# A change to a kernel

A Trainium2 kernel in raw Bass. Each change is traced through the code before it is run; then its result is given, and at the end why.

## The inputs

The reference program's inputs, by name, type and shape:

~~~text
x: float32 [16, 256, 128]
ctx_1024: float32 [16, 1601, 128]
L0_attn_Wqk: float32 [128, 256]
L0_attn_bqk: float32 [256]
L0_attn_Wv: float32 [128, 128]
L0_attn_bv: float32 [128]
L0_attn_Wn: float32 [128, 16]
L0_attn_bn: float32 [16]
L0_attn_Wo: float32 [128, 128]
L0_attn_bo: float32 [128]
L0_xattn_Wq: float32 [128, 128]
L0_xattn_Wk: float32 [128, 128]
L0_xattn_Wv: float32 [128, 128]
L0_xattn_Wo: float32 [128, 128]
L0_ffn_wqkv: float32 [2, 128, 1536]
L0_ffn_q_scale: float32 [2, 64]
L0_ffn_k_scale: float32 [2, 64]
L0_ffn_wo: float32 [2, 512, 128]
L0_ffn_ln_g: float32 [2, 128]
L0_ffn_ln_b: float32 [2, 128]
L0_ffn_w1: float32 [2, 128, 682]
L0_ffn_b1: float32 [2, 682]
L0_ffn_w2: float32 [2, 341, 128]
L0_ffn_b2: float32 [2, 128]
~~~

## The kernel

This version passes the check below. Parts that the changes do not touch are left out, as marked.

~~~python
from contextlib import ExitStack
import concourse.bass as bass
from concourse import mybir
from concourse.bass import ds
F32 = mybir.dt.float32
BF16 = mybir.dt.bfloat16
I32 = mybir.dt.int32
ALU = mybir.AluOpType
ACT = mybir.ActivationFunctionType
AX = mybir.AxisListType
P = 128
B, S, D = 16, 256, 128
T = B * S
H, HD = 16, 8
HG, HL = 4, 4
# ... lines 16 to 21 stand in the diff
KCH = CTXP // HG
VCH = [(0, 4), (4, 7), (7, 10), (10, 13)]
CH = 512
NCH = T // CH
FH, FD = 8, 64
INNER = FH * FD
WINDOW = 64
DEPTH = 2
HID = 341
HC = (HID + P - 1) // P
NEG = -3.0e38
PHASES = (1, 2, 3)
class Own:
    def __init__(self, eng, sem, per):
        self.eng, self.sem, self.per, self.base, self.n = eng, sem, per, 0, 0
    def turn(self, i):
        assert self.n in (0, self.per), (self.n, self.per)
        self.base, self.n = i * self.per, 0
    def step(self, ins):
        ins.then_inc(self.sem, 1)
        self.n += 1
        return self.n
    def wait(self, n=None):
        self.eng.wait_ge(self.sem, self.base + (self.n if n is None else n))
def layer_norm(nc, tag, norms, src, dst, loads=(), zeros=()):
    ones_mean, eps, pick, run = norms["ones_mean"], norms["eps"], norms["pick"], norms["runs"]
    norms["runs"] += 1
    base, NG, WARM = run * NCH, NCH // 4, 7
    mean_ready, centered, square_ready, var_ready, log_ready, guess_ready, newton, spread, normed = norms["sems"]
    with ExitStack() as ctx:
        sb = lambda name, shape, dt: ctx.enter_context(nc.sbuf_tensor(f"{tag}_{name}", shape, dt))
        ps = lambda name, shape: ctx.enter_context(nc.psum_tensor(f"{tag}_{name}", shape, F32))
        sem = lambda name: ctx.enter_context(nc.semaphore(f"{tag}_{name}"))
# ... lines 55 to 57 left out
        mean = [ps(f"mean{u}", [P, CH]) for u in range(3)]
        var = [ps(f"var{g}", [P, CH]) for g in range(NG)]
        wide = [ps(f"wide{u}", [P, CH]) for u in range(3)]
        early = sb("early", [P, 1], F32)
        at = [slice(n * CH, (n + 1) * CH) for n in range(NCH)]
        landed = sem("landed") if loads else None
        cleared = sem("cleared") if zeros else None
        block = ctx.enter_context(nc.Block())
        if loads:
            @block.sync
            def _(sp):
                for tile, dram in loads:
                    sp.dma_start(tile, dram).then_inc(landed, 16)
                sp.wait_ge(landed, 16 * len(loads))
        if zeros:
            @block.gpsimd
            def _(pool):
                for n, ap in enumerate(zeros):
                    pool.memset(ap, 0.0).then_inc(cleared, 1)
                    pool.wait_ge(cleared, n + 1)
        @block.tensor
        def _(pe):
# ... lines 80 to 90 left out
            for n in range(NCH - 4, NCH):
# ... lines 92 to 95 left out
            for n in range(NCH):
# ... lines 97 to 104 left out
        def _(dve):
            def refine(g):
                done = (run * NG + g) * 3
                dve.wait_ge(guess_ready, (run * NG + g) * 2 + 2)
                dve.scalar_tensor_tensor(rsquare[g][:, :], var[g][:, :], eps[:, 0:1], rsquare[g][:, :],
                                         ALU.add, ALU.mult).then_inc(newton, 1)
                dve.wait_ge(newton, done + 1)
                dve.tensor_scalar(rsquare[g][:, :], rsquare[g][:, :], -0.5, 1.5, ALU.mult, ALU.add).then_inc(newton, 1)
                dve.wait_ge(newton, done + 2)
                dve.tensor_tensor(rstd[g][:, :], rsquare[g][:, :], rstd[g][:, :], ALU.mult).then_inc(newton, 1)
            for n in range(NCH):
# ... lines 116 to 119 left out
            for n in range(NCH):
                dve.wait_ge(spread, base + n + 1)
                dve.tensor_tensor(dst[:, at[n]], wide[n % 3][:, :], dst[:, at[n]], ALU.mult).then_inc(normed, 1)
        @block.scalar
        def _(act):
            def log(g):
                act.wait_ge(var_ready, base + 4 * g + 4)
                act.activation(rstd[g][:, :], var[g][:, :], ACT.Ln, bias=eps[:, 0:1]).then_inc(log_ready, 1)
            act.activation(early[:, :], eps[:, :], ACT.Ln)
            for n in range(NCH):
                if n >= 4:
                    act.wait_ge(var_ready, base + n - 3)
                act.wait_ge(centered, base + n + 1)
                act.activation(square[n % 4][:, :], dst[:, at[n]], ACT.Square).then_inc(square_ready, 1)
            for g in range(NG):
                log(g)
            for g in range(NG):
                act.wait_ge(log_ready, run * NG + g + 1)
# ... lines 138 to 144 stand in the diff
        sem = lambda name: ctx.enter_context(nc.semaphore(f"r_{name}"))
        hc = [sb(f"hc{u}", [P, CH]) for u in range(2)]
        inv_n = [sb(f"inv_n{u}", [P, CH]) for u in range(2)]
        q32 = [sb(f"q32{u}", [P, CH]) for u in range(2)]
        k32 = [sb(f"k32{u}", [P, CH]) for u in range(2)]
        psq = [ps(f"psq{u}", [P, CH]) for u in range(2)]
        psk = [ps(f"psk{u}", [P, CH]) for u in range(2)]
        psn = [ps(f"psn{u}", [P, CH]) for u in range(2)]
        psv = [ps(f"psv{u}", [P, CH]) for u in range(2)]
        h_ready, projected, neg_bn = sem("h_ready"), sem("projected"), sem("neg_bn")
        n_exp, k_ready, hi_ready, mid_ready = sem("n_exp"), sem("k_ready"), sem("hi_ready"), sem("mid_ready")
# ... lines 156 to 183 stand in the diff
            act.wait_ge(neg_bn, 1)
            with act.Fori(0, NCH // 2) as i:
                for u in range(2):
                    n = 2 * i + u
                    at = ds(n * CH, CH)
                    act.wait_ge(projected, n + 1)
                    act.activation(inv_n[u][:, :], psn[u][:, :], ACT.Exp, bias=nbn[:, 0:1], scale=-1.0).then_inc(n_exp, 1)
                    act.activation(k32[u][:, :], psk[u][:, :], ACT.Identity, bias=w["bk"][:, 0:1]).then_inc(k_ready, 1)
                    act.wait_ge(k_ready, n + 1)
                    act.activation(kp[:, 0, at], k32[u][:, :], ACT.Copy).then_inc(hi_ready, 1)
                    act.wait_ge(q_ready, n + 1)
                    act.activation(qp[:, 0, at], q32[u][:, :], ACT.Copy).then_inc(hi_ready, 1)
                    act.wait_ge(rest, 2 * n + 1)
                    act.activation(kp[:, 1, at], k32[u][:, :], ACT.Copy).then_inc(mid_ready, 1)
                    act.wait_ge(rest, 2 * n + 2)
                    act.activation(qp[:, 1, at], q32[u][:, :], ACT.Copy).then_inc(mid_ready, 1)
        @block.vector
        def _(dve):
            with dve.Fori(0, NCH // 2) as i:
                for u in range(2):
                    n = 2 * i + u
                    at = ds(n * CH, CH)
                    dve.wait_ge(n_exp, n + 1)
                    dve.scalar_tensor_tensor(q32[u][:, :], psq[u][:, :], w["bq"][:, 0:1], inv_n[u][:, :],
                                             ALU.add, ALU.mult).then_inc(q_ready, 1)
                    dve.tensor_tensor(vtok[:, ds(n * (CH // P), CH // P), :],
                                      psv[u][:, :].rearrange("p (t n) -> p t n", n=P),
                                      w["bv"][:, :].unsqueeze(1).broadcast_to([P, CH // P, P]),
                                      ALU.add).then_inc(v_ready, 1)
                    for m, (x, parts) in enumerate(((k32[u], kp), (q32[u], qp))):
                        dve.wait_ge(hi_ready, 2 * n + m + 1)
                        dve.tensor_tensor(x[:, :], x[:, :], parts[:, 0, at], ALU.subtract).then_inc(rest, 1)
# ... lines 216 to 222 stand in the diff
        sem = lambda name: ctx.enter_context(nc.semaphore(f"a_{name}"))
# ... lines 224 to 338 stand in the diff
            r = (a * PARTS + b) * HD
            sp.dma_start(tiles["qx"][e][r:r + HD, :, :], tiles["qp"][64 * e:64 * e + 64, a, queries]).then_inc(stacked, 16)
            sp.dma_start(tiles["kx"][e][r:r + HD, :, :], tiles["kp"][64 * e:64 * e + 64, b, :]).then_inc(stacked, 16)
def cross_start(nc, zT, w, tiles):
    with ExitStack() as ctx:
        sb = lambda name, shape, dt=F32: ctx.enter_context(nc.sbuf_tensor(f"xq_{name}", shape, dt))
        ps = lambda name, shape: ctx.enter_context(nc.psum_tensor(f"xq_{name}", shape, F32))
        sem = lambda name: ctx.enter_context(nc.semaphore(f"xq_{name}"))
        qp, kp, cT, vnext = tiles["qp"], tiles["kp"], tiles["cT"], tiles["vnext"]
        rest = [sb(f"rest{u}", [P, CH]) for u in range(4)]
        psq = [ps(f"psq{u}", [P, CH]) for u in range(4)]
        psv = [ps(f"psv{c}", [P, CH]) for c in range(4)]
        projected, hi_ready, rest_ready = sem("projected"), sem("hi_ready"), sem("rest_ready")
        mid_ready, lo_ready, stacked = sem("mid_ready"), sem("lo_ready"), sem("stacked")
        v_projected, v_copied = sem("v_projected"), sem("v_copied")
        block = ctx.enter_context(nc.Block())
        def groups(eng, body):
            body(0, KCH, kp, lambda u: slice(u * KCH, (u + 1) * KCH))
            with eng.Fori(1, NCH // 4 + 1) as i:
                body(i, CH, qp, lambda u: ds((4 * (i - 1) + u) * CH, CH))
        @block.sync
        def _(sp):
            kx, qx = tiles["kx"][0], tiles["qx"][0]
            for b, ready in enumerate((hi_ready, mid_ready, lo_ready)):
                sp.wait_ge(ready, 4)
                for a in range(PARTS):
                    r = (a * PARTS + b) * HD
                    sp.dma_start(kx[r:r + HD, :, :], kp[0:64, b, :]).then_inc(stacked, 16)
            for a, ready in enumerate((hi_ready, mid_ready, lo_ready)):
                sp.wait_ge(ready, 5)
                for b in range(PARTS):
                    r = (a * PARTS + b) * HD
                    sp.dma_start(qx[r:r + HD, :, :], qp[0:64, a, 0:S]).then_inc(stacked, 16)
            sp.wait_ge(stacked, 2 * COMBOS * 16)
        @block.tensor
        def _(pe):
            for c in range(4):
                pe.matmul(psq[c][:, 0:KCH], w["wk"][:, :], cT[:, c * KCH:(c + 1) * KCH],
                          start=True, stop=True).then_inc(projected, 1)
            with pe.Fori(1, NCH // 4 + 1) as i:
                for u in range(4):
                    pe.wait_ge(rest_ready, 4 * (i - 1) + u + 1)
                    pe.matmul(psq[u][:, :], w["wq"][:, :], zT[:, ds((4 * (i - 1) + u) * CH, CH)],
                              start=True, stop=True).then_inc(projected, 1)
            for c, (a, b) in enumerate(VCH):
                for j in range(a, b):
                    ins = pe.matmul(psv[c][:, (j - a) * P:(j - a + 1) * P], cT[:, j * P:(j + 1) * P],
                                    w["wv"][:, :], start=True, stop=True)
                ins.then_inc(v_projected, 1)
        @block.scalar
        def _(act):
            def group(i, width, parts, at):
                for u in range(4):
                    act.wait_ge(projected, 4 * i + u + 1)
                    act.activation(parts[:, 0, at(u)], psq[u][:, 0:width], ACT.Copy).then_inc(hi_ready, 1)
                for u in range(4):
                    act.wait_ge(rest_ready, 4 * i + u + 1)
                    act.activation(parts[:, 1, at(u)], rest[u][:, 0:width], ACT.Copy).then_inc(mid_ready, 1)
            groups(act, group)
            for c, (a, b) in enumerate(VCH):
                act.wait_ge(v_projected, c + 1)
                act.activation(vnext[:, a:b, :], psv[c][:, 0:(b - a) * P].rearrange("p (t n) -> p t n", n=P),
                               ACT.Copy).then_inc(v_copied, 1)
        @block.vector
        def _(dve):
            def group(i, width, parts, at):
                for u in range(4):
                    dve.wait_ge(hi_ready, 4 * i + u + 1)
                    if not isinstance(i, int):
                        dve.wait_ge(lo_ready, 4 * (i - 1) + u + 1)
                    dve.tensor_tensor(rest[u][:, 0:width], psq[u][:, 0:width], parts[:, 0, at(u)],
                                      ALU.subtract).then_inc(rest_ready, 1)
                for u in range(4):
                    dve.wait_ge(mid_ready, 4 * i + u + 1)
                    dve.tensor_tensor(parts[:, 2, at(u)], rest[u][:, 0:width], parts[:, 1, at(u)],
                                      ALU.subtract).then_inc(lo_ready, 1)
            groups(dve, group)
def cross_attention(nc, xT, w, tiles, context):
# ... lines 417 to 422 left out
    with ExitStack() as ctx:
        sb = lambda name, shape, dt=F32: ctx.enter_context(nc.sbuf_tensor(f"x_{name}", shape, dt))
        ps = lambda name, shape: ctx.enter_context(nc.psum_tensor(f"x_{name}", shape, F32))
        sem = lambda name: ctx.enter_context(nc.semaphore(f"x_{name}"))
        cT, kx, qx, kp, vnext = (tiles[k] for k in ("cT", "kx", "qx", "kp", "vnext"))
# ... lines 428 to 430 left out
        oT = sb("oT", [P, S])
        pss = [ps(f"pss{r}", [P, HL, S]) for r in range(2)]
        acc = [ps(f"acc{r}", [P, CH]) for r in range(2)]
        psk = ps("psk", [P, CH])
        psv = ps("psv", [P, CH])
        c_landed, stacked = sem("c_landed"), [sem(f"stacked{e}") for e in range(2)]
        k_projected, k_cut, v_projected, v_copied, v_set = (
            sem("k_projected"), sem("k_cut"), sem("v_projected"), sem("v_copied"), sem("v_set"))
        scored, weighed, mixed, o_ready = sem("scored"), sem("weighed"), sem("mixed"), sem("o_ready")
        out_ready, added = sem("out_ready"), sem("added")
        block = ctx.enter_context(nc.Block())
        def turns(eng, body):
            body(0, 0)
            with eng.Fori(0, B // 2 - 1) as i:
                body(2 * i + 1, 1)
                body(2 * i + 2, 0)
            body(B - 1, 1, last=True)
        @block.sync
        def _(sp):
            def load(n):
                sp.dma_start(cT[:, :], context[ds(n, 1), :, :].rearrange("a p s -> (a p) s")).then_inc(c_landed, 16)
            def stack(n, e):
                stack_half(sp, e, tiles, ds(n * S, S), slice(0, CTXP), stacked[e])
            def turn(n, par, last=False):
                if not (isinstance(n, int) and n == 0):
                    sp.wait_ge(scored, n * UNITS)
                stack(n, 1)
                if not last:
                    sp.wait_ge(k_cut, (n + 1) * 4 * HG)
                    stack(n + 1, 0)
                    if not (isinstance(n, int) and n == B - 2):
                        sp.wait_ge(v_projected, (n + 1) * HG)
                        load(n + 2)
# ... lines 464 to 470 left out
        def _(pe):
            def project_keys(m, c):
                pe.wait_ge(c_landed, m * 16)
                if not (isinstance(m, int) and m == 1 and c == 0):
                    pe.wait_ge(k_cut, ((m - 1) * HG + c) * 4 - 2)
# ... lines 476 to 499 left out
            def mix(n, par, u):
                g, j = u // ST, u % ST
                if j == 0:
                    pe.wait_ge(v_set, n * HG + g + 1)
                if u == 0 and not (isinstance(n, int) and n < 2):
                    pe.wait_ge(o_ready, n - 1)
                pe.wait_ge(weighed, n * UNITS + u + 1)
                for h in range(HL):
                    ins = pe.matmul(acc[par][32 * h:32 * h + 32, 0:S], v[:, j, g, h, :],
                                    probs[u % NP][:, h, :], start=(u == 0), stop=(u == UNITS - 1))
                ins.then_inc(mixed, 1)
            def project_out(n):
                pe.wait_ge(o_ready, n + 1)
                pe.matmul(psv[:, 0:S], w["wo"][:, :], oT[:, :], start=True, stop=True).then_inc(out_ready, 1)
            def turn(n, par, last=False):
                first = isinstance(n, int) and n == 0
                for u in range(UNITS):
                    if u + 2 < UNITS:
                        score(n, u + 2)
                    elif not last:
                        score(n + 1, u + 2 - UNITS)
                    mix(n, par, u)
                    if u == WO_AT and not first:
                        project_out(n - 1)
                    if u in K_AT and not last:
                        project_keys(n + 1, K_AT[u])
                    if u in V_AT and not last:
                        project_values(n + 1, V_AT[u])
# ... lines 528 to 532 left out
        def _(act):
            def turn(n, par, last=False):
                for u in range(UNITS):
                    act.wait_ge(scored, n * UNITS + u + 1)
                    if not (isinstance(n, int) and n == 0 and u < NP):
                        act.wait_ge(mixed, n * UNITS + u - NP + 1)
                    act.activation(probs[u % NP][:, :, :], pss[u % 2][:, :, :], ACT.Sigmoid,
                                   scale=HD ** -0.5).then_inc(weighed, 1)
            turns(act, turn)
        @block.vector
        def _(dve):
# ... lines 544 to 569 left out
            def add(n):
                dve.wait_ge(out_ready, n + 1)
                at = ds(n * S, S)
                dve.tensor_tensor(xT[:, at], psv[:, 0:S], xT[:, at], ALU.add).then_inc(added, 1)
            def turn(n, par, last=False):
# ... lines 575 to 599 left out
def local_attention(nc, tag, zT, w):
# ... lines 601 to 605 left out
    with ExitStack() as ctx:
        sb = lambda name, shape, dt=F32: ctx.enter_context(nc.sbuf_tensor(f"{tag}_{name}", shape, dt))
        ps = lambda name, shape: ctx.enter_context(nc.psum_tensor(f"{tag}_{name}", shape, F32))
        sem = lambda name: ctx.enter_context(nc.semaphore(f"{tag}_{name}"))
# ... lines 610 to 625 left out
        oT = sb("oT", [P, FH // 2, S])
# ... lines 627 to 631 left out
        pso = ps("pso", [P, FH // 2, S])
        ready, shifted, qk_projected, squared = sem("ready"), sem("shifted"), sem("qk_projected"), sem("squared")
        v_projected, v_ready, summed, raw_ready = sem("v_projected"), sem("v_ready"), sem("summed"), sem("raw_ready")
# ... lines 635 to 638 left out
        turned, copied, valued, o_ready = sem("turned"), sem("copied"), sem("valued"), sem("o_ready")
        out_ready, added = sem("out_ready"), sem("added")
        block = ctx.enter_context(nc.Block())
# ... lines 642 to 646 left out
        def turns(eng, body):
            for n in range(-2, 2):
                body(n, n % 2)
            with eng.Fori(1, B // 2 - 1) as i:
                for u in range(2):
                    body(2 * i + u, u)
            for n in range(B - 2, B + 1):
                body(n, n % 2)
# ... lines 655 to 671 left out
        def _(pool):
# ... lines 673 to 685 left out
            def turn(n, u):
                for s in range(NSU):
                    if s == 3:
                        turn_halves(n + 2, 0)
                        join(n + 2, u, 0)
                    if s == 4:
                        turn_halves(n + 2, 1)
                        join(n + 2, u, 1)
# ... lines 694 to 696 left out
        def _(pe):
# ... lines 698 to 759 left out
            def project_out(n):
                if exists(n):
                    pe.wait_ge(o_ready, 2 * n + 2)
                    pe.wait_ge(v_ready, 2 * n + 4 if exists(n + 1) else 2 * B)
                    for p in range(FH // 2):
                        ins = pe.matmul(psvy[:, 0:S], w["wo"][:, p, :], oT[:, p, :], start=(p == 0), stop=(p == FH // 2 - 1))
                    ins.then_inc(out_ready, 1)
            def turn(n, u):
# ... lines 768 to 787 left out
        def _(dve):
# ... lines 789 to 858 left out
            def add(n):
                if exists(n):
                    dve.wait_ge(out_ready, n + 1)
                    at = ds(n * S, S)
                    dve.tensor_tensor(zT[:, at], psvy[:, 0:S], zT[:, at], ALU.add).then_inc(added, 1)
            def turn(n, u):
# ... lines 865 to 897 left out
        def _(act):
# ... lines 899 to 933 left out
            def copy_out(n, b):
                if exists(n):
                    act.wait_ge(valued, n * NSU + (4, 6)[b])
                    at_least(act, out_ready, n)
                    act.activation(oT[:, 2 * b:2 * b + 2, :], pso[:, 2 * b:2 * b + 2, :], ACT.Copy).then_inc(o_ready, 1)
            def turn(n, u):
# ... lines 940 to 958 left out
def shift_tokens(nc, tag, zT, hs):
    with ExitStack() as ctx:
        shifted = ctx.enter_context(nc.semaphore(f"{tag}_shifted"))
        block = ctx.enter_context(nc.Block())
        by_batch = lambda x: x[64:P, :].rearrange("p (b s) -> p b s", b=B)
        @block.vector
        def _(dve):
            dve.tensor_copy(hs[0:64, :], zT[0:64, :]).then_inc(shifted, 1)
            dve.tensor_copy(by_batch(hs)[:, :, 1:S], by_batch(zT)[:, :, 0:S - 1]).then_inc(shifted, 1)
            dve.memset(by_batch(hs)[:, :, 0:1], 0.0).then_inc(shifted, 1)
            dve.wait_ge(shifted, 3)
def gated_unit(nc, tag, zT, hs, w):
    with ExitStack() as ctx:
        sb = lambda name, shape, dt=F32: ctx.enter_context(nc.sbuf_tensor(f"{tag}_{name}", shape, dt))
        ps = lambda name, shape: ctx.enter_context(nc.psum_tensor(f"{tag}_{name}", shape, F32))
        sem = lambda name: ctx.enter_context(nc.semaphore(f"{tag}_{name}"))
        psa = [ps(f"psa{c}", [P, CH]) for c in range(HC)]
        psg = [ps(f"psg{c}", [P, CH]) for c in range(HC)]
        psy = ps("psy", [P, CH])
        gelu = [sb(f"gelu{c}", [P, CH]) for c in range(HC)]
        gated = [[sb(f"gated{u}{c}", [P, CH]) for c in range(HC)] for u in range(2)]
        affine, up, gelu_ready, gate_ready = sem("affine"), sem("up"), sem("gelu_ready"), sem("gate_ready")
        down, added = sem("down"), sem("added")
        block = ctx.enter_context(nc.Block())
        def chunks(eng, body):
            body(0, 0)
            with eng.Fori(0, NCH // 2 - 1) as i:
                for u in range(2):
                    body(2 * i + 1 + u, 1 - u)
            body(NCH - 1, 1)
        @block.tensor
        def _(pe):
# ... lines 991 to 997 left out
            def narrow(n, u):
                pe.wait_ge(gate_ready, HC * (n + 1))
                if not isinstance(n, int) or n > 0:
                    pe.wait_ge(added, n)
# ... lines 1002 to 1004 left out
            def chunk(n, u):
                widen(n, 0)
                if not isinstance(n, int) or n > 0:
                    narrow(n - 1, 1 - u)
                widen(n, 1)
                widen(n, 2)
# ... lines 1011 to 1015 left out
        def _(act):
            with act.Fori(0, NCH) as n:
                for c in range(HC):
                    act.wait_ge(up, HC * n + c + 1)
                    act.activation(gelu[c][:, :], psg[c][:, :], ACT.Gelu,
                                   bias=w["b1"][:, HC + c:HC + c + 1]).then_inc(gelu_ready, 1)
        @block.vector
        def _(dve):
            def add(n):
                dve.wait_ge(down, n + 1)
                at = ds(n * CH, CH)
                dve.scalar_tensor_tensor(zT[:, at], psy[:, :], w["b2"][:, 0:1], zT[:, at],
                                         ALU.add, ALU.add).then_inc(added, 1)
            def chunk(n, u):
                for c in range(HC):
                    dve.wait_ge(gelu_ready, HC * n + c + 1)
                    dve.scalar_tensor_tensor(gated[u][c][:, :], psa[c][:, :], w["b1"][:, c:c + 1], gelu[c][:, :],
                                             ALU.add, ALU.mult).then_inc(gate_ready, 1)
                    if c == 0 and (not isinstance(n, int) or n > 0):
                        add(n - 1)
            dve.tensor_scalar(hs[:, :], hs[:, :], w["ln_g"][:, 0:1], w["ln_b"][:, 0:1], ALU.mult, ALU.add).then_inc(affine, 1)
            chunks(dve, chunk)
            add(NCH - 1)
def build(nc, a, out):
    with ExitStack() as ctx:
        sb = lambda name, shape, dt=F32: ctx.enter_context(nc.sbuf_tensor(name, shape, dt))
        xT = sb("xT", [P, T])
        zT = sb("zT", [P, T])
# ... lines 1044 to 1046 left out
        norms = {"ones_mean": ones_mean, "eps": eps, "pick": pick, "runs": 0, "sems": [
            ctx.enter_context(nc.semaphore(f"norm_{n}")) for n in (
                "mean_ready", "centered", "square_ready", "var_ready", "log_ready", "guess_ready", "newton",
                "spread", "normed")]}
        loaded, made, stored = (ctx.enter_context(nc.semaphore(n)) for n in ("loaded", "made", "stored"))
        if 1 in PHASES or 2 in PHASES or 3 in PHASES:
            with nc.Block() as block:
                @block.sync
                def _(sp):
                    sp.dma_start(xT[:, :], a["x"]).then_inc(loaded, 16)
                    sp.wait_ge(loaded, 16)
                @block.vector
                def _(dve):
                    dve.memset(pick[:, :], 0.0).then_inc(made, 1)
                    dve.wait_ge(made, 1)
                    for c in range(4):
                        dve.memset(pick[32 * c:32 * c + 1, :], 1.0).then_inc(made, 1)
                    dve.memset(ones_mean[:, :], 1.0 / D)
                    dve.memset(eps[:, :], 1e-5).then_inc(made, 1)
                    dve.wait_ge(made, 6)
        if 1 in PHASES:
            with ExitStack() as c1:
                w, loads = tiles_for(nc, c1, "w1", {
                    "wq": (a["r_wq"], [P, D]), "wk": (a["r_wk"], [P, D]), "wn": (a["r_wn"], [P, D]),
                    "wv": (a["r_wv"], [P, D]), "bq": (a["r_bq"], [P, 1]), "bk": (a["r_bk"], [P, 1]),
                    "bn": (a["r_bn"], [P, 1]), "bv": (a["r_bv"], [P, D]), "wo": (a["r_wo"], [P, D]),
                    "bo": (a["r_bo"], [P, 1]), "causal": (a["causal"], [P, S])})
                s1 = lambda name, shape, dt=F32: c1.enter_context(nc.sbuf_tensor(name, shape, dt))
                q9, k9 = ([s1(f"{x}9{m}", [P, H, 2 * S], BF16) for m in range(2)] for x in "qk")
                vb = [s1(f"vb{u}", [P, 2, HG, HL, 32]) for u in range(2)]
                layer_norm(nc, "n1", norms, xT, zT, loads,
# ... lines 1078 to 1085 stand in the diff
                    "wq": (a["x_wq"], [P, D]), "wk": (a["x_wk"], [P, D]), "wv": (a["x_wv"], [P, D]),
                    "wo": (a["x_wo"], [P, D])})
                s2 = lambda name, shape, dt=F32: c2.enter_context(nc.sbuf_tensor(f"x_{name}", shape, dt))
                tiles = {"cT": s2("cT", [P, CTXP]), "qp": s2("qp", [P, PARTS, T], BF16),
                         "kp": s2("kp", [P, PARTS, CTXP], BF16), "vnext": s2("vnext", [P, ST, D]),
                         "v": s2("v", [P, ST, HG, HL, 32]),
                         "kx": [s2(f"kx{e}", [P, H // 2, CTXP], BF16) for e in range(2)],
                         "qx": [s2(f"qx{e}", [P, H // 2, S], BF16) for e in range(2)]}
                loads.append((tiles["cT"][:, :], a["context"][0, :, :]))
                layer_norm(nc, "n2", norms, xT, zT, loads,
                           [x[64:P, :, :].bitcast(F32) for x in (*tiles["qx"], *tiles["kx"])]
                           + [tiles["v"][:, :, :, :, :]])
                cross_start(nc, zT, w, tiles)
                cross_attention(nc, xT, w, tiles, a["context"])
        if 3 in PHASES:
            with ExitStack() as c3:
                ws, loads = [], []
                for l in range(DEPTH):
                    w, more = tiles_for(nc, c3, f"w3{l}", {
                        "wqkv": (a["f_wqkv"][l], [P, 3 * INNER]), "wo": (a["f_wo"][l], [P, FH // 2, D]),
# ... lines 1106 to 1110 left out
                        "w2": (a["f_w2"][l], [P, HC, D]), "b2": (a["f_b2"][l], [P, 1])})
                    ws.append(w)
                    loads += more
                layer_norm(nc, "n3", norms, xT, zT, loads)
                hs = c3.enter_context(nc.sbuf_tensor("hs", [P, T], F32))
                for l, w in enumerate(ws):
                    local_attention(nc, f"l{l}", zT, w)
                    shift_tokens(nc, f"t{l}", zT, hs)
                    layer_norm(nc, f"m{l}", norms, hs, hs)
                    gated_unit(nc, f"g{l}", zT, hs, w)
            with ExitStack() as c4:
                done = c4.enter_context(nc.semaphore("sum_done"))
                block = c4.enter_context(nc.Block())
                @block.vector
                def _(dve):
                    dve.tensor_tensor(xT[:, :], xT[:, :], zT[:, :], ALU.add).then_inc(done, 1)
                    dve.wait_ge(done, 1)
        with nc.Block() as block:
            @block.sync
            def _(sp):
                sp.dma_start(out, xT[:, :]).then_inc(stored, 16)
                sp.wait_ge(stored, 16)
def tiles_for(nc, ctx, tag, table):
    tiles = {k: ctx.enter_context(nc.sbuf_tensor(f"{tag}_{k}", shape, F32)) for k, (_, shape) in table.items()}
    return tiles, [(tiles[k][tuple(slice(None) for _ in shape)], dram) for k, (dram, shape) in table.items()]
def layouts(x, ctx_1024, L0_attn_Wqk, L0_attn_bqk, L0_attn_Wv, L0_attn_bv, L0_attn_Wn, L0_attn_bn, L0_attn_Wo,
# ... lines 1137 to 1156 left out
    w2 = np.zeros((DEPTH, HC * P, D), np.float32)
    w2[:, 0:HID] = np.asarray(L0_ffn_w2)
    qk_scales = np.stack([np.asarray(L0_ffn_q_scale), np.asarray(L0_ffn_k_scale)], 1)
    both = lambda g: f(np.broadcast_to(g(qk_scales)[:, None], (DEPTH, P, 2, FD)))
# ... lines 1161 to 1206 left out
~~~

## The check

Each version is built for the chip and then run in the instruction-level simulator with its race detector on. The run must end, and the outputs must be finite and agree with the reference within bounds. A version can fail by a data race, a semaphore race, a deadlock, NaN or inf, wrong values, a read of memory that it has not written, or a refusal by the build. The simulator fills memory that was never written with NaN and refuses most reads of bytes that still belong to an earlier tile. The race detector takes semaphore waits and drains, with what follows from them, as order. Queue order serves between TensorE's matmuls and transposes, except in the row-tile case below; on another engine it does not order a compute instruction's write after an earlier compute instruction's read, whatever the distance. It also counts as data races, when nothing orders them, two engines on one PSUM bank and 32-partition quadrant, reads included; two matmuls from different row tiles of one tiling mode into one bank and quadrant; and two Pool instructions in which different Q7 cores both read or both write the same 16 partitions, the cores being counted from each operand's start partition. A wait on an engine's compute instruction covers its earlier compute instructions. Most reads of SBUF or PSUM bytes last written under another tensor's name are refused, padding included.

## Change 1, to the kernel above

~~~diff
--- before.py
+++ after.py
@@ -16,6 +16,7 @@
 PARTS = 3
 COMBOS = PARTS * PARTS
 ROWS = COMBOS * HD
+PAIR_DMAS = 2 * COMBOS
 CTX = 1601
 ST = (CTX + P - 1) // P
 CTXP = ST * P
@@ -138,7 +139,14 @@
                 act.activation(rstd[g][:, :], rstd[g][:, :], ACT.Exp, scale=-0.5).then_inc(guess_ready, 1)
                 act.wait_ge(guess_ready, (run * NG + g) * 2 + 1)
                 act.activation(rsquare[g][:, :], rstd[g][:, :], ACT.Square).then_inc(guess_ready, 1)
-def retention_project(nc, zT, w, qp, kp, vtok):
+def stack_pair(sp, m, qp, kp, q9, k9, packed):
+    for a in range(PARTS):
+        for b in range(PARTS):
+            r = (a * PARTS + b) * HD
+            at = ds(m * 2 * S, 2 * S)
+            sp.dma_start(q9[r:r + HD, :, :], qp[:, a, at]).then_inc(packed, 16)
+            sp.dma_start(k9[r:r + HD, :, :], kp[:, b, at]).then_inc(packed, 16)
+def retention_project(nc, zT, w, qp, kp, vtok, q9, k9, packed):
     with ExitStack() as ctx:
         sb = lambda name, shape, dt=F32: ctx.enter_context(nc.sbuf_tensor(f"r_{name}", shape, dt))
         ps = lambda name, shape: ctx.enter_context(nc.psum_tensor(f"r_{name}", shape, F32))
@@ -156,28 +164,42 @@
         q_ready, v_ready, rest, last = sem("q_ready"), sem("v_ready"), sem("rest"), sem("last")
         nbn = sb("nbn", [P, 1])
         block = ctx.enter_context(nc.Block())
+        def chunks(eng, body):
+            for u in range(2):
+                body(u, u)
+            with eng.Fori(1, NCH // 2) as i:
+                for u in range(2):
+                    body(2 * i + u, u)
+        assert CH == 2 * S
+        @block.sync
+        def _(sp):
+            for m in range(2):
+                sp.wait_ge(last, 2 * m + 2)
+                stack_pair(sp, m, qp, kp, q9[m], k9[m], packed[m])
+            for m in range(2):
+                sp.wait_ge(packed[m], PAIR_DMAS * 16)
         @block.tensor
         def _(pe):
-            with pe.Fori(0, NCH // 2) as i:
-                for u in range(2):
-                    n = 2 * i + u
-                    pe.wait_ge(h_ready, n + 1)
-                    pe.matmul(psn[u][:, :], w["wn"][:, :], hc[u][:, :], start=True, stop=True)
-                    pe.matmul(psq[u][:, :], w["wq"][:, :], hc[u][:, :], start=True, stop=True)
-                    pe.matmul(psk[u][:, :], w["wk"][:, :], hc[u][:, :], start=True, stop=True)
-                    for t in range(CH // P):
-                        ins = pe.matmul(psv[u][:, t * P:(t + 1) * P], hc[u][:, t * P:(t + 1) * P],
-                                        w["wv"][:, :], start=True, stop=True)
-                    ins.then_inc(projected, 1)
+            def chunk(n, u):
+                pe.wait_ge(h_ready, n + 1)
+                if not isinstance(n, int):
+                    pe.wait_ge(k_ready, n - 1)
+                    pe.wait_ge(v_ready, n - 1)
+                pe.matmul(psn[u][:, :], w["wn"][:, :], hc[u][:, :], start=True, stop=True)
+                pe.matmul(psq[u][:, :], w["wq"][:, :], hc[u][:, :], start=True, stop=True)
+                pe.matmul(psk[u][:, :], w["wk"][:, :], hc[u][:, :], start=True, stop=True)
+                for t in range(CH // P):
+                    ins = pe.matmul(psv[u][:, t * P:(t + 1) * P], hc[u][:, t * P:(t + 1) * P],
+                                    w["wv"][:, :], start=True, stop=True)
+                ins.then_inc(projected, 1)
+            chunks(pe, chunk)
         @block.gpsimd
         def _(pool):
-            for u in range(2):
-                pool.tensor_copy(hc[u][:, :], zT[:, u * CH:(u + 1) * CH]).then_inc(h_ready, 1)
-            with pool.Fori(0, NCH // 2 - 1) as i:
-                for u in range(2):
-                    n = 2 * i + u
-                    pool.wait_ge(last, 2 * n + 2)
-                    pool.tensor_copy(hc[u][:, :], zT[:, ds((n + 2) * CH, CH)]).then_inc(h_ready, 1)
+            def chunk(n, u):
+                if not isinstance(n, int):
+                    pool.wait_ge(projected, n - 1)
+                pool.tensor_copy(hc[u][:, :], zT[:, ds(n * CH, CH)]).then_inc(h_ready, 1)
+            chunks(pool, chunk)
         @block.scalar
         def _(act):
             act.mul(nbn[:, :], w["bn"][:, :], -1.0).then_inc(neg_bn, 1)
@@ -216,7 +238,7 @@
                     for m, (x, parts) in enumerate(((k32[u], kp), (q32[u], qp))):
                         dve.wait_ge(mid_ready, 2 * n + m + 1)
                         dve.tensor_tensor(parts[:, 2, at], x[:, :], parts[:, 1, at], ALU.subtract).then_inc(last, 1)
-def retention(nc, xT, w, qp, kp, vtok, causal, q9, k9, vb):
+def retention(nc, xT, w, qp, kp, vtok, causal, q9, k9, vb, packed):
     with ExitStack() as ctx:
         sb = lambda name, shape, dt=F32: ctx.enter_context(nc.sbuf_tensor(f"a_{name}", shape, dt))
         ps = lambda name, shape: ctx.enter_context(nc.psum_tensor(f"a_{name}", shape, F32))
@@ -224,115 +246,117 @@
         m0 = [sb(f"m0{r}", [P, HL, S]) for r in range(2)]
         m1 = [sb(f"m1{r}", [P, HL, P]) for r in range(2)]
         oT = [sb(f"oT{u}", [P, S]) for u in range(2)]
-        ps0 = [ps(f"ps0{r}", [P, HL, S]) for r in range(2)]
-        ps1 = ps("ps1", [P, HL, P])
+        ps0 = [ps(f"ps0{r}", [P, HL, P]) for r in range(2)]
+        ps_full = [ps(f"ps_full{r}", [P, HL, P]) for r in range(2)]
+        ps1 = [ps(f"ps1{r}", [P, HL, P]) for r in range(2)]
         pso = ps("pso", [P, CH])
         psy = ps("psy", [P, CH])
-        packs = [sem(f"packs{u}") for u in range(2)]
         v_ready = sem("v_ready")
-        score0, score1, masked0, masked1 = sem("score0"), sem("score1"), sem("masked0"), sem("masked1")
+        score0, score_full, score1 = sem("score0"), sem("score_full"), sem("score1")
+        masked0, copied, masked1 = sem("masked0"), sem("copied"), sem("masked1")
         mixed, o_ready, out_ready, added = sem("mixed"), sem("o_ready"), sem("out_ready"), sem("added")
         block = ctx.enter_context(nc.Block())
-        NDMA = 2 * COMBOS
+        def turns(eng, body):
+            for w4 in range(4):
+                body(w4, w4)
+            with eng.Fori(1, B // 4) as i:
+                for w4 in range(4):
+                    body(4 * i + w4, w4)
+        diagonal = causal[:, 0:P].unsqueeze(1).broadcast_to([P, HL, P])
         @block.sync
         def _(sp):
-            def stack(m, w):
-                for a in range(PARTS):
-                    for b in range(PARTS):
-                        r = (a * PARTS + b) * HD
-                        at = ds(m * 2 * S, 2 * S)
-                        sp.dma_start(q9[w][r:r + HD, :, :], qp[:, a, at]).then_inc(packs[w], 16)
-                        sp.dma_start(k9[w][r:r + HD, :, :], kp[:, b, at]).then_inc(packs[w], 16)
-            stack(0, 0)
-            stack(1, 1)
             with sp.Fori(0, B // 4 - 1) as i:
-                for w in range(2):
-                    sp.wait_ge(score1, (2 * i + w + 1) * 2 * HG)
-                    stack(2 * i + w + 2, w)
+                for w2 in range(2):
+                    sp.wait_ge(score1, (2 * i + w2 + 1) * 2 * HG)
+                    stack_pair(sp, 2 * i + w2 + 2, qp, kp, q9[w2], k9[w2], packed[w2])
         @block.gpsimd
         def _(pool):
-            def spread_values(n, u):
+            def turn(n, w4):
+                if not isinstance(n, int) or n >= 2:
+                    pool.wait_ge(mixed, (n - 1) * HG)
                 for g in range(HG):
                     lo = g * HL * HD
-                    ins = pool.tensor_copy(vb[u][:, :, g, :, HD * g:HD * (g + 1)],
+                    ins = pool.tensor_copy(vb[w4 % 2][:, :, g, :, HD * g:HD * (g + 1)],
                                            vtok[:, ds(2 * n, 2), lo:lo + HL * HD].rearrange("p t (h d) -> p t h d", h=HL))
                 ins.then_inc(v_ready, 1)
-            for u in range(2):
-                spread_values(u, u)
-            with pool.Fori(0, B // 2 - 1) as i:
-                for u in range(2):
-                    n = 2 * i + u
-                    pool.wait_ge(mixed, (n + 1) * HG)
-                    spread_values(n + 2, u)
+            turns(pool, turn)
         @block.tensor
         def _(pe):
-            with pe.Fori(0, B // 4) as i:
-                for w4 in range(4):
-                    n, wp, u = 4 * i + w4, w4 // 2, w4 % 2
-                    q, k = q9[wp][:, :, u * S:(u + 1) * S], k9[wp][:, :, u * S:(u + 1) * S]
-                    def scores(g):
-                        c = n * HG + g
-                        pe.wait_ge(masked0, c + 1)
+            def project_out(n, u):
+                pe.wait_ge(o_ready, n + 1)
+                pe.matmul(psy[:, 0:S], w["wo"][:, :], oT[u][:, :], start=True, stop=True).then_inc(out_ready, 1)
+            def turn(n, w4):
+                u = w4 % 2
+                q, k = q9[w4 // 2][:, :, u * S:(u + 1) * S], k9[w4 // 2][:, :, u * S:(u + 1) * S]
+                def scores(g):
+                    c = n * HG + g
+                    for out, signal, left, kat, qat in ((ps0, score0, masked0, slice(0, P), slice(0, P)),
+                                                        (ps_full, score_full, copied, slice(0, P), slice(P, S)),
+                                                        (ps1, score1, masked1, slice(P, S), slice(P, S))):
+                        if not isinstance(c, int) or c >= 2:
+                            pe.wait_ge(left, c - 1)
                         for h in range(HL):
-                            ins = pe.matmul(ps0[g % 2][:, h, :], k[:, HL * g + h, 0:P], q[:, HL * g + h, :],
+                            ins = pe.matmul(out[g % 2][:, h, :], k[:, HL * g + h, kat], q[:, HL * g + h, qat],
                                             start=True, stop=True)
-                        ins.then_inc(score0, 1)
-                        pe.wait_ge(masked1, c + 1)
-                        for h in range(HL):
-                            ins = pe.matmul(ps1[:, h, :], k[:, HL * g + h, P:S], q[:, HL * g + h, P:S],
-                                            start=True, stop=True)
-                        ins.then_inc(score1, 1)
-                    def mix(g):
-                        c = n * HG + g
-                        at = slice(u * S, (u + 1) * S)
-                        if g == 0:
-                            pe.wait_ge(v_ready, n + 1)
-                        pe.wait_ge(masked0, c + 3)
-                        for h in range(HL):
-                            pe.matmul(pso[32 * h:32 * h + 32, at], vb[u][:, 0, g, h, :],
-                                      m0[g % 2][:, h, :], start=(g == 0), stop=False)
-                        pe.wait_ge(masked1, c + 2)
-                        for h in range(HL):
-                            ins = pe.matmul(pso[32 * h:32 * h + 32, u * S + P:(u + 1) * S], vb[u][:, 1, g, h, :],
-                                            m1[g % 2][:, h, :], start=False, stop=(g == HG - 1))
-                        ins.then_inc(mixed, 1)
-                    if u == 0:
-                        pe.wait_ge(packs[wp], (i + 1) * NDMA * 16)
-                    scores(0)
-                    for g in range(1, HG):
-                        scores(g)
-                        mix(g - 1)
-                    mix(HG - 1)
-                    pe.wait_ge(o_ready, n + 1)
-                    pe.matmul(psy[:, 0:S], w["wo"][:, :], oT[u][:, :], start=True, stop=True).then_inc(out_ready, 1)
+                        ins.then_inc(signal, 1)
+                def mix(g):
+                    c = n * HG + g
+                    if g == 0:
+                        pe.wait_ge(v_ready, n + 1)
+                    pe.wait_ge(masked0, c + 1)
+                    pe.wait_ge(copied, c + 1)
+                    for h in range(HL):
+                        pe.matmul(pso[32 * h:32 * h + 32, u * S:(u + 1) * S], vb[u][:, 0, g, h, :], m0[g % 2][:, h, :],
+                                  start=(g == 0), stop=False)
+                    pe.wait_ge(masked1, c + 1)
+                    for h in range(HL):
+                        ins = pe.matmul(pso[32 * h:32 * h + 32, u * S + P:(u + 1) * S], vb[u][:, 1, g, h, :],
+                                        m1[g % 2][:, h, :], start=False, stop=(g == HG - 1))
+                    ins.then_inc(mixed, 1)
+                if u == 0:
+                    pe.wait_ge(packed[w4 // 2], (n - w4 + 4) * (PAIR_DMAS * 4))
+                scores(0)
+                scores(1)
+                if not isinstance(n, int) or n > 0:
+                    project_out(n - 1, 1 - u)
+                mix(0)
+                for g in range(2, HG):
+                    scores(g)
+                    mix(g - 1)
+                mix(HG - 1)
+            turns(pe, turn)
+            project_out(B - 1, 1)
         @block.vector
         def _(dve):
-            dve.memset(m0[0][:, 0, 0:1], 0.0).then_inc(masked0, 2)
-            dve.memset(m1[0][:, 0, 0:1], 0.0).then_inc(masked1, 1)
-            with dve.Fori(0, B // 2) as i:
-                for u in range(2):
-                    n = 2 * i + u
-                    for g in range(HG):
-                        c = n * HG + g
-                        dve.wait_ge(score0, c + 1)
-                        dve.tensor_tensor(m0[g % 2][:, :, :], ps0[g % 2][:, :, :],
-                                          causal[:, :].unsqueeze(1).broadcast_to([P, HL, S]),
-                                          ALU.mult).then_inc(masked0, 1)
-                        dve.wait_ge(score1, c + 1)
-                        dve.tensor_tensor(m1[g % 2][:, :, :], ps1[:, :, :],
-                                          causal[:, 0:P].unsqueeze(1).broadcast_to([P, HL, P]),
-                                          ALU.mult).then_inc(masked1, 1)
-                    dve.wait_ge(out_ready, n + 1)
-                    at = ds(n * S, S)
-                    dve.scalar_tensor_tensor(xT[:, at], psy[:, 0:S], w["bo"][:, 0:1], xT[:, at],
-                                             ALU.add, ALU.add).then_inc(added, 1)
+            def add(n):
+                dve.wait_ge(out_ready, n + 1)
+                at = ds(n * S, S)
+                dve.scalar_tensor_tensor(xT[:, at], psy[:, 0:S], w["bo"][:, 0:1], xT[:, at],
+                                         ALU.add, ALU.add).then_inc(added, 1)
+            def turn(n, w4):
+                for g in range(HG):
+                    c = n * HG + g
+                    dve.wait_ge(score0, c + 1)
+                    dve.tensor_tensor(m0[g % 2][:, :, 0:P], ps0[g % 2][:, :, :], diagonal,
+                                      ALU.mult).then_inc(masked0, 1)
+                    dve.wait_ge(score1, c + 1)
+                    dve.tensor_tensor(m1[g % 2][:, :, :], ps1[g % 2][:, :, :], diagonal,
+                                      ALU.mult).then_inc(masked1, 1)
+                    if g == 1 and (not isinstance(n, int) or n > 0):
+                        add(n - 1)
+            turns(dve, turn)
+            add(B - 1)
         @block.scalar
         def _(act):
-            with act.Fori(0, B // 2) as i:
-                for u in range(2):
-                    n = 2 * i + u
-                    act.wait_ge(mixed, (n + 1) * HG)
-                    act.activation(oT[u][:, :], pso[:, u * S:(u + 1) * S], ACT.Copy).then_inc(o_ready, 1)
+            def turn(n, w4):
+                u = w4 % 2
+                for g in range(HG):
+                    c = n * HG + g
+                    act.wait_ge(score_full, c + 1)
+                    act.activation(m0[g % 2][:, :, P:S], ps_full[g % 2][:, :, :], ACT.Copy).then_inc(copied, 1)
+                act.wait_ge(mixed, (n + 1) * HG)
+                act.activation(oT[u][:, :], pso[:, u * S:(u + 1) * S], ACT.Copy).then_inc(o_ready, 1)
+            turns(act, turn)
 def stack_half(sp, e, tiles, queries, keys, stacked):
     for a in range(PARTS):
         for b in range(PARTS):
@@ -1078,8 +1102,9 @@
                            [x[64:P, :, :].bitcast(F32) for x in (*q9, *k9)] + [x[:, :, :, :, :] for x in vb])
                 qp, kp = s1("qp", [P, PARTS, T], BF16), s1("kp", [P, PARTS, T], BF16)
                 vtok = s1("vtok", [P, T // P, D])
-                retention_project(nc, zT, w, qp, kp, vtok)
-                retention(nc, xT, w, qp, kp, vtok, w["causal"], q9, k9, vb)
+                packed = [c1.enter_context(nc.semaphore(f"packed{m}")) for m in range(2)]
+                retention_project(nc, zT, w, qp, kp, vtok, q9, k9, packed)
+                retention(nc, xT, w, qp, kp, vtok, w["causal"], q9, k9, vb, packed)
         if 2 in PHASES:
             with ExitStack() as c2:
                 w, loads = tiles_for(nc, c2, "w2", {
~~~

### Trace

**Step 1. Hunks in order.**
- Constants: `PAIR_DMAS = 2 * COMBOS` = 18.
- `stack_pair`: the 18 DMAs of a pair, `qp`/`kp` to `q9`/`k9`, on `packed`.
- `retention_project` signature gains `q9, k9, packed`.
- `retention_project` body: `chunks` peels n = 0, 1; a sync queue stacks pairs 0 and 1; PE gains waits on `k_ready`, `v_ready`; Pool's refill of `hc` waits on `projected` instead of `last`.
- `retention`: `ps0` narrowed, `ps_full` new, `ps1` doubled; `copied`, `score_full` new; seed memsets removed; ACT copies the unmasked half; `project_out` and `add` lag one turn; the first two pairs are no longer stacked here.
- `build`: two `packed` semaphores in `c1`, passed to both.

**Step 2. Does the new Pool wait protect `hc`?** `pool.wait_ge(projected, n - 1)` for n = 2 needs 1. That increment sits on the last psv matmul of chunk 0, and covers PE's earlier reads of `hc[0]`. For n = 7 it needs 6, chunk 5. `Fori(1, 4)` gives n = 2..7, so with the peeled two all eight chunks run once. `h_ready` reaches n + 1 as PE expects.

**Step 3. What did the removed `last` wait also guard?** It kept chunk n from starting until chunk n-2 had finished everywhere. Candidates are the PSUM banks, `inv_n`, `k32` and `q32`.

PSUM: PE at n = 2 waits `k_ready` ≥ 1, so ACT's reads of psn[0] and psk[0] are over (Exp precedes Identity), and `v_ready` ≥ 1, so DVE's reads of psq[0] and psv[0] are over. Eight tensors of one bank each leave no shared bank.

`inv_n[0]`: ACT's Exp of chunk 2 follows `projected` ≥ 3, hence `v_ready` ≥ 1, after DVE's read in chunk 0.

`k32[0]`: DVE's final reader is the `last` subtraction of chunk 0, which comes after `v_ready` 1. That wait alone does not cover it. But ACT in chunk 1 runs `act.wait_ge(q_ready, n + 1)` with value 2, and DVE's second q instruction follows both `last` subtractions of chunk 0 in order. A wait on an instruction covers its earlier ones, so ACT's chunk 2 write is ordered. ACT's own mid copies of chunk 0 are covered by the same chain, since DVE waited `mid_ready`.

`q32[0]`: DVE's chunk 2 write against its own chunk 0 read needs more than queue order. DVE waits `n_exp` ≥ 3, which ACT issues after `q_ready` ≥ 2. The chain closes through ACT. At n = 7 the same values shifted hold.

**Step 4. Is the early stacking ordered after all its inputs?** `sp.wait_ge(last, 2 * m + 2)`: m = 0 waits 2, the q half of chunk 0. DVE before it had waited `mid_ready` ≥ 2 and `hi_ready` ≥ 2, so ACT's parts 0 and 1 are written as well. Since CH = 2·S = 512, pair m is exactly chunk m, as the assert states. Later chunks write other columns. The rows of `q9`/`k9` above 64 were zeroed under the same tensors in the earlier layer-norm block; `pool.wait_ge(cleared, n + 1)` finishes there. Rows 0..71 are written by nine combos of 8.

**Step 5. `packed` counts.** Each stack adds 18·16 = 288. PE waits `(n - w4 + 4) * (PAIR_DMAS * 4)`: first trip 4·72 = 288; at n = 4 or 6, 8·72 = 576; at n = 12, 16·72 = 1152. Every wait is for the whole total issued so far, which meets the Trainium skill's DMA warning that partial counts say nothing. Can a later stack fill an earlier wait? `sp.wait_ge(score1, (2 * i + w2 + 1) * 2 * HG)` is 8 for pair 2, reached only after PE passed its 288 wait. It also ends all reads of `q9[0]` by turns 0 and 1, ps0 and ps_full scores included, because those precede score1 on PE. Three trips issue pairs 2..7.

**Step 6. PSUM in `retention`.** [P, 4, 128] fp32 is 2048 bytes, one bank: six score banks, `pso`, `psy`, eight in all. `ps0[g % 2]` at c = 2 waits `masked0` ≥ 1; `ps_full` waits `copied` ≥ 1; `ps1` waits `masked1` ≥ 1. Each frees the bank of c-2. The first two groups have no earlier reader.

**Step 7. `m0` and `m1` reuse.** DVE and ACT write disjoint column ranges of `m0`. For c = 2 both wait on score signals issued by `scores(2)`, placed after `mix(0)` on PE. At turn 1, `scores(0)` is c = 4, after `mix(2)` and `mix(3)`; c = 5 is after `mix(3)`. So both slots are read before the signal. `mix` waits `masked0`, `copied` and `masked1` ≥ c + 1, so both halves are fresh and the seed memsets have no remaining waiter offset.

**Step 8. `pso`, one bank shared by two halves.** ACT reads half u after `mixed` (n+1)·4. Could PE write the other half meanwhile? In turn n + 1 the first `pso` write is `mix(0)`, behind `project_out(n)` with `pe.wait_ge(o_ready, n + 1)`. ACT is out by then. `start=(g == 0)` clears the bits of the bank and quadrant, including the finished half, whose data the Trainium skill says stay; the second matmul's columns were set by the first.

**Step 9. `psy` has no wait on `added`.** Does `project_out(n-1)` overwrite what `add(n-2)` reads? In turn n, `scores(1)` has c = 4n + 1 and waits `masked1` ≥ 4n. DVE's masked1 number 4n is the g = 3 instruction of turn n-1, after `add(n-2)` at g = 1. Covered. The final `project_out(15)` follows `mix(3)`'s `masked1` ≥ 64, after `add(14)`.

**Step 10. Deadlock and remaining waits.** In turn 1 PE needs `o_ready` ≥ 1; ACT's copy needs `mixed` 4, already issued. DVE's `add(0)` needs `out_ready` 1, and PE reaches it needing only masks of turn 0. `copied` ≥ 4 for c = 5 comes before ACT's `pso` copy. No cycle. `oT[u]`: ACT writes for n after `mixed` (n+1)·4, after `project_out(n-2)` in turn n-1. Pool: `mixed` ≥ (n-1)·4 frees `vb[n % 2]`; all four copies start at partition 0, so cores stay on their own partitions.

**Step 11. Values.** ACT copies queries 128..255 against keys 0..127 unmasked. This equals the old product only if `causal[:, P:S]` is all ones. Its contents are left out in `layouts`; the name and its reuse as `causal[:, 0:P]` for the second diagonal agree with a plain 0/1 mask. The printed lines show no decay.

**Step 12. Legality.** The ACT copy is PSUM to SBUF, DVE has one PSUM input per instruction, Pool touches only SBUF. SBUF does not grow.

**Step 13. Weighing.** No fault was found. The riskiest new access is the chunk 2 overwrite of `k32[0]` and `q32[0]`, closed by `act.wait_ge(q_ready, n + 1)` of the preceding chunk; next is `psy`, closed by the `masked1` wait. The residue is the unseen mask content. The forecast is a pass.

Verdict before the run: it passes the check (chance of passing: 87 in 100).

### Result

The version passed the check.

## Why change 1 passed

A near version failed with a data race:

~~~text
PsumBankConflict: PSUM bank conflict (core 0): Activation READ(a_ps00) and the earlier DVE READ(a_ps00) both use PSUM bank 0, partitions 0-31, and nothing orders them: the earlier instruction is DVE instruction #78 and engine Activation is only synchronized with DVE instructions through #77.
Prior Instruction I-1679 : DVE TensorTensor wait:S[a_score0]>=1 out=[dt.float32@a_m00_set:[[1024, 128], [256, 4], [1, 128]]] in=[dt.float32@a_ps00_set:[[1024, 128], [256, 4], [1, 128]], dt.float32@w1_causal_set:[[256, 128], [0, 4], [1, 128]]] op=AluOpType.mult  update:S[a_masked0]++1
[cut]
~~~

From that version to this one (the hunks that bear on the fault; one other is left out):

~~~diff
--- before.py
+++ after.py
@@ -247,11 +247,12 @@
         m1 = [sb(f"m1{r}", [P, HL, P]) for r in range(2)]
         oT = [sb(f"oT{u}", [P, S]) for u in range(2)]
-        ps0 = [ps(f"ps0{r}", [P, HL, S]) for r in range(2)]
+        ps0 = [ps(f"ps0{r}", [P, HL, P]) for r in range(2)]
+        ps_full = [ps(f"ps_full{r}", [P, HL, P]) for r in range(2)]
         ps1 = [ps(f"ps1{r}", [P, HL, P]) for r in range(2)]
         pso = ps("pso", [P, CH])
         psy = ps("psy", [P, CH])
         v_ready = sem("v_ready")
-        score0, score1, masked0, masked1, copied0 = (
-            sem("score0"), sem("score1"), sem("masked0"), sem("masked1"), sem("copied0"))
+        score0, score_full, score1 = sem("score0"), sem("score_full"), sem("score1")
+        masked0, copied, masked1 = sem("masked0"), sem("copied"), sem("masked1")
         mixed, o_ready, out_ready, added = sem("mixed"), sem("o_ready"), sem("out_ready"), sem("added")
         block = ctx.enter_context(nc.Block())
@@ -290,17 +291,13 @@
                 def scores(g):
                     c = n * HG + g
-                    if not isinstance(c, int) or c >= 2:
-                        pe.wait_ge(masked0, c - 1)
-                        pe.wait_ge(copied0, c - 1)
-                    for h in range(HL):
-                        ins = pe.matmul(ps0[g % 2][:, h, :], k[:, HL * g + h, 0:P], q[:, HL * g + h, :],
-                                        start=True, stop=True)
-                    ins.then_inc(score0, 1)
-                    if not isinstance(c, int) or c >= 2:
-                        pe.wait_ge(masked1, c - 1)
-                    for h in range(HL):
-                        ins = pe.matmul(ps1[g % 2][:, h, :], k[:, HL * g + h, P:S], q[:, HL * g + h, P:S],
-                                        start=True, stop=True)
-                    ins.then_inc(score1, 1)
+                    for out, signal, left, kat, qat in ((ps0, score0, masked0, slice(0, P), slice(0, P)),
+                                                        (ps_full, score_full, copied, slice(0, P), slice(P, S)),
+                                                        (ps1, score1, masked1, slice(P, S), slice(P, S))):
+                        if not isinstance(c, int) or c >= 2:
+                            pe.wait_ge(left, c - 1)
+                        for h in range(HL):
+                            ins = pe.matmul(out[g % 2][:, h, :], k[:, HL * g + h, kat], q[:, HL * g + h, qat],
+                                            start=True, stop=True)
+                        ins.then_inc(signal, 1)
                 def mix(g):
                     c = n * HG + g
@@ -341,5 +338,5 @@
                     c = n * HG + g
                     dve.wait_ge(score0, c + 1)
-                    dve.tensor_tensor(m0[g % 2][:, :, 0:P], ps0[g % 2][:, :, 0:P], diagonal,
+                    dve.tensor_tensor(m0[g % 2][:, :, 0:P], ps0[g % 2][:, :, :], diagonal,
                                       ALU.mult).then_inc(masked0, 1)
                     dve.wait_ge(score1, c + 1)
@@ -356,6 +353,6 @@
                 for g in range(HG):
                     c = n * HG + g
-                    act.wait_ge(score0, c + 1)
-                    act.activation(m0[g % 2][:, :, P:S], ps0[g % 2][:, :, P:S], ACT.Copy).then_inc(copied0, 1)
+                    act.wait_ge(score_full, c + 1)
+                    act.activation(m0[g % 2][:, :, P:S], ps_full[g % 2][:, :, :], ACT.Copy).then_inc(copied, 1)
                 act.wait_ge(mixed, (n + 1) * HG)
                 act.activation(oT[u][:, :], pso[:, u * S:(u + 1) * S], ACT.Copy).then_inc(o_ready, 1)
~~~

The easiest break is in `retention`, where DVE and ACT now share the score products of keys 0..127. DVE masks queries 0..127 while ACT copies queries 128..255, and nothing orders the two.

The near version kept both in `ps0` as `[P, HL, S]`. At 1024 bytes per head, heads 0 and 1 fill one 2 KiB bank and heads 2 and 3 the next, so each bank holds columns of both kinds. `dve.wait_ge(score0, c + 1)` and `act.wait_ge(score0, c + 1)` released both readers at once. The message names ACT's READ(a_ps00) against DVE's I-1679, the `TensorTensor` waiting on `a_score0`: bank 0, partitions 0-31. The rule is in the check, and the PSUM page states it too: two engines on one bank and quadrant collide, reads against reads included.

Here `ps0` and `ps_full` are separate `[P, HL, P]` tensors of 2048 bytes, one bank each. DVE waits `score0`, ACT waits `score_full`, and each bank has one reader. PE refills a bank only after `pe.wait_ge(left, c - 1)`, with `left` being `masked0` or `copied`. The count is six score banks plus `pso` and `psy`: eight.

On a chip. No chip run of this version is shown, and a pass in the simulator leaves that open.

The trace in hindsight. The forecast was right. Step 6 carries the deciding fact, one 2048-byte bank per score tensor, with the reuse waits; but it never says that DVE and ACT would collide if they read one bank, which is the hazard the near run shows. Step 13 ranks `k32`/`q32` first instead, a risk that its `q_ready` chain does close. Recounted and correct: 288, 576 and 1152 on `packed`, `masked1` ≥ 4n before `project_out(n-1)`, and 64 before the last one. Step 11 rested on the left-out contents of `causal`. The result settles that doubt: the unmasked copy of queries 128..255 agreed with the reference within the bounds.

To carry over. When a change splits one engine's read of a PSUM tensor between two engines, work out from the row's bytes which banks each slice touches; disjoint columns of one bank and 32-partition quadrant still conflict, even for two reads, unless waits or drains, with what follows from them, order them.
